# A change to a kernel

A Trainium2 kernel in raw Bass. Each change is traced through the code before it is run; then its result is given, and at the end why.

## The inputs

From the reference program:

~~~python
kernel_name = 'mk_seq_postln_d1_jaxref_r4_ca74e2'
~~~

The reference program's inputs, by name, type and shape:

~~~text
L0_attn_x: float32 [32, 512, 256]
L0_attn_Wq: float32 [256, 256]
L0_attn_bq: float32 [256]
L0_attn_Aq: float32 [8, 256]
L0_attn_Bq: float32 [256, 8]
L0_attn_Wk: float32 [256, 256]
L0_attn_bk: float32 [256]
L0_attn_Ak: float32 [8, 256]
L0_attn_Bk: float32 [256, 8]
L0_attn_Wv: float32 [256, 256]
L0_attn_bv: float32 [256]
L0_attn_Av: float32 [8, 256]
L0_attn_Bv: float32 [256, 8]
L0_attn_Wo: float32 [256, 256]
L0_attn_bo: float32 [256]
L0_attn_Ao: float32 [8, 256]
L0_attn_Bo: float32 [256, 8]
L0_ffn_ln_w: float32 [256]
L0_ffn_ln_b: float32 [256]
L0_ffn_Wqkv: float32 [1536, 256]
L0_ffn_Wout_l: float32 [256, 512]
L0_ffn_rt_q: float32 [1, 256]
L0_ffn_rt_kv: float32 [1, 256]
L0_ffn_gamma: float32 [256]
L0_ffn_Wq: float32 [512, 256]
L0_ffn_Wkv: float32 [1024, 256]
L0_ffn_Wout_h: float32 [256, 512]
L0_ffn_null_kv: float32 [2, 8, 64]
L0_ffn_null_q: float32 [256]
~~~

## The kernel

This version passes the check below. Parts that the changes do not touch are left out, as marked.

~~~python
import math
from contextlib import ExitStack
import concourse.bass as bass
from concourse import mybir
F32 = mybir.dt.float32
BF16 = mybir.dt.bfloat16
F32R = mybir.dt.float32r
HI, LO = 0, 1
ALU = mybir.AluOpType
ACT = mybir.ActivationFunctionType
AX = mybir.AxisListType
P = 128
NB = 32
S = 512
E = 256
T = S // P
C = E // P
# ... lines 18 to 25 left out
IN2 = H2 * D2
M2 = IN2 // P
W2H = D2 + 1
WIN = 64
# ... lines 30 to 94 left out
def seq(tensor, n):
    return tensor[n:n + 1, :, :] if isinstance(n, int) else tensor[bass.ds(n, 1), :, :]
def block_kernel(nc, x, xT, wq, wk, wv, wo, aq, ak, av, ao, bq_, bk_, bv_, bo_,
# ... lines 98 to 100 left out
    with ctx:
        def sb(name, shape, dt=F32):
            return ctx.enter_context(nc.sbuf_tensor(name, shape, dt))
        def sem(name):
            return ctx.enter_context(nc.semaphore(name))
        def dram(name, shape, dt=F32):
            return nc.dram_tensor(name, shape, dt, kind="Internal").ap()
        parts_d = dram("parts_d", (2, 2, 3, C * P, S), BF16)
        norm_d = dram("norm_d", (NB, P, T * E))
        light_d = dram("light_d", (NB, P, T * E))
        route_d = dram("route_d", (NB, 2 * T, P))
# ... lines 112 to 115 left out
        w_v = sb("w_v", [P, C, E]); w_o = sb("w_o", [P, C, E])
        b_q = sb("b_q", [P, C]); b_k = sb("b_k", [P, C])
        b_v = sb("b_v", [P, E]); b_o = sb("b_o", [P, E])
        lnw = sb("lnw", [P, C]); lnb = sb("lnb", [P, C]); gam = sb("gam", [P, C])
        rt = sb("rt", [P, 2, E])
# ... lines 121 to 134 stand in the diff
        s_shift_in = [step_sem(f"s_shift_in{g}") for g in range(G1)]
        s_s2 = step_sem("s_s2"); s_p = step_sem("s_p")
        s_pv = step_sem("s_pv"); s_ot = step_sem("s_ot")
# ... lines 138 to 148 stand in the diff
            lora_a = sb1("lora_a", [RANK, 4, E]); lora_b = sb1("lora_b", [RANK, 4, E])
            with nc.Block() as block:
                @block.sync
                def _(sp):
                    for n, (w, wt, a, bT) in enumerate(weights):
                        sp.dma_start(w[:, :, :], wt.rearrange("(c p) e -> p c e", p=P)).then_inc(s_w, 16)
                        sp.dma_start(lora_a[:, n, :], a).then_inc(s_w, 16)
                        sp.dma_start(lora_b[:, n, :], bT).then_inc(s_w, 16)
                    for dst, src in ((b_q, bq_), (b_k, bk_), (lnw, ln_w), (lnb, ln_b), (gam, gamma)):
                        sp.dma_start(dst[:, :], src.rearrange("(c p) -> p c", p=P),
                                     allow_slow_non_contiguous=True).then_inc(s_w, 16)
                    for dst, src in ((b_v, bv_), (b_o, bo_)):
                        sp.dma_start(dst[:, :], src.rearrange("(a e) -> a e", a=1).broadcast_to([P, E])).then_inc(s_w, 16)
                    sp.dma_start(rt[:, 0, :], rt_q.broadcast_to([P, E])).then_inc(s_w, 16)
                    sp.dma_start(rt[:, 1, :], rt_kv.broadcast_to([P, E])).then_inc(s_w, 16)
                @block.gpsimd
                def _(pool):
                    nc.gpsimd.memset(half[:, :], -0.5).then_inc(s_init, 1)
                    nc.gpsimd.memset(ident[:, :], 0.0).then_inc(s_ident, 1)
                    pool.wait_ge(s_ident, 1)
                    nc.gpsimd.affine_select(out=ident[:, :], in_=ident[:, :], compare_op=ALU.not_equal, fill=1.0,
                                            base=0, pattern=[[-1, P]], channel_multiplier=1).then_inc(s_ident, 1)
                @block.tensor
                def _(pe):
                    pe.wait_ge(s_w, 16 * 21)
                    for n in range(4):
                        for c in range(C):
                            nc.tensor.matmul(PS[:, n, c * E:(c + 1) * E], lora_a[:, n, c * P:(c + 1) * P],
                                             lora_b[:, n, :], start=True, stop=True).then_inc(s_lora, 1)
                @block.vector
                def _(dve):
                    for n, (w, _, _, _) in enumerate(weights):
                        dve.wait_ge(s_lora, C * (n + 1))
                        nc.vector.scalar_tensor_tensor(
                            out=w[:, :, :], in0=PS[:, n, :].rearrange("p (c e) -> p c e", c=C), scalar=LORA,
                            in1=w[:, :, :], op0=ALU.mult, op1=ALU.add).then_inc(s_lora_used, 1)
                    dve.wait_ge(s_lora_used, 4)
                    nc.vector.tensor_scalar(b_q[:, :], b_q[:, :], D1 ** -0.5, None, ALU.mult).then_inc(s_ready, 1)
                    dve.wait_ge(s_ready, 1)
        with ExitStack() as c1:
            def sb1(name, shape, dt=F32):
# ... lines 190 to 197 stand in the diff
            nmax = sb1("nmax", [P, H1 * T])
            shift = sb1("shift", [4 * T, 2, SHIFT, P], BF16)
            shift_r = sb1("shift_r", [4 * T, P])
# ... lines 201 to 232 stand in the diff
                @block.vector
                def _(dve):
                    for n in range(2):
                        nc.vector.memset(vx[n][:, :, :, D1:W1], 1.0).then_inc(s_init, 1)
                        nc.vector.memset(ks[n][DEEP:DEEP + SHIFT, :, :], 1.0).then_inc(s_init, 1)
# ... lines 238 to 243 stand in the diff
                    for m in range(16):
                        for k in range(4):
                            for name in tiles_of(m, k, has):
                                at[f, name] = len(tiles)
                                tiles.append(TAKEN_BY[name.split()[0]](name))
                def full(f, name):
                    return at[f, name] + 1
                def taken(f, name):
                    return at_place(at[f, name])
# ... lines 253 to 260 left out
                with nc.Block() as block:
                    @block.sync
                    def _(sp):
                        for f, (p, par, has) in enumerate(phases):
                            loads, nexts, curs, prevs = (before(f, piece) for piece in ("load", "next", "cur", "prev"))
                            def stack(group, to):
                                for n, (dst, which) in enumerate(((qs[to], Q_PARTS), (ks[to], K_PARTS))):
                                    for j, m in enumerate(which):
                                        sp.dma_start(dst[D1 * j:D1 * (j + 1), 4 * group:4 * group + 4, :],
                                                     parts_d[to, n, m, 4 * D1 * group:4 * D1 * (group + 1), :]
                                                     .rearrange("(h d) s -> d h s", d=D1)).then_inc(s_stack[group], 16)
                            def shifts(group, nexts=nexts, par=par):
                                sp.wait_ge(s_shift, 4 * nexts + group + 1)
                                for m in range(SHIFT):
                                    sp.dma_start(qs[1 - par][DEEP + m:DEEP + m + 1, 4 * group:4 * group + 4, :]
# ... lines 276 to 285 stand in the diff
                                stack(3, 1 - par)
                            if "prev" in has:
                                if had(f, "prev"):
                                    sp.wait_ge(*taken(f - 1, "O 7"))
                                sp.dma_start(x_s[:, :, :], seq(x, p - 1).rearrange("a (t p) e -> p (a t) e", p=P)).then_inc(s_x, 16)
                            if "xT" in has:
# ... lines 292 to 324 stand in the diff
                            if "prev" in has:
                                sp.wait_ge(*taken(f, "lz 1"))
                                sp.dma_start(seq(light_d, p - 1).rearrange("a p e -> (a p) e"),
# ... lines 328 to 336 left out
                    def _(pool):
                        chain = [0]
                        def link(ins):
                            chain[0] += 1
                            ins.then_inc(s_pool, 1)
# ... lines 342 to 352 stand in the diff
                                link(pool_pow(sc[:, 1, :], sc[:, 0, :]))
                                pool.sem_inc(s_rstd, 1)
                                link(nc.gpsimd.tensor_tensor(sc[:, 2, :], sc[:, 1, :], sc[:, 1, :], ALU.mult))
                                link(nc.gpsimd.tensor_tensor(sc[:, 3, :], sc[:, 2, :], v, ALU.mult))
                                link(nc.gpsimd.tensor_scalar(sc[:, 4, :], sc[:, 3, :], EPS_LN, None, ALU.add))
                                link(pool_pow(sc[:, 5, :], sc[:, 4, :]))
                                pool.wait_ge(s_x1, T * (prevs + 1))
                                for t in range(T):
# ... lines 361 to 389 stand in the diff
                                    if "cur" in has:
                                        n = 64 * curs + 4 * m + k
                                        act.wait_ge(s_s2, n + 1)
                                        if n >= 8:
                                            act.wait_ge(s_pv, (n - 8) // 4 + 1)
                                        nc.scalar.activation(probs[:, n % 8, :], PS[:, 2 + n % 2, :], ACT.Exp).then_inc(s_p, 1)
                                        if k == 2 and m and m % 4 == 0:
                                            heads_out(m // 4 - 1)
                                    for name in tiles_of(m, k, has):
                                        kind, n = name.split()[0], int((name + " 0").split()[1])
                                        b = bank(f, name)
# ... lines 401 to 406 stand in the diff
                                            continue
                                        if TAKEN_BY[kind](name) != BY_ACT:
                                            continue
                                        act.wait_ge(c_full, full(f, name))
                                        if kind == "aT":
                                            ins = nc.scalar.activation(aT[:, n, :], b, ACT.Copy)
                                        elif kind == "qk":
                                            ins = nc.scalar.activation(qk32[:, n, :], b, ACT.Identity,
                                                                       bias=(b_q, b_k)[n // C][:, n % C:n % C + 1],
                                                                       scale=D1 ** -0.5 if n < C else 1.0)
# ... lines 417 to 426 stand in the diff
                                        elif kind == "lp":
                                            if prevs:
                                                act.wait_ge(s_vodd, 16 * prevs)
                                            ins = nc.scalar.activation(vl[:, n - 2 * M2, :, 0:D2],
# ... lines 431 to 436 stand in the diff
                                        ins.then_inc(c_act, 1)
                            if "cur" in has:
                                heads_out(3)
                    @block.vector
                    def _(dve):
                        chain = [0]
                        def link(ins):
                            chain[0] += 1
                            ins.then_inc(s_dve, 1)
                            dve.wait_ge(s_dve, chain[0])
                        for f, (p, par, has) in enumerate(phases):
                            loads, nexts, curs, prevs = (before(f, piece) for piece in ("load", "next", "cur", "prev"))
                            def parts_of_max(hg, nexts=nexts):
                                n = 68 * nexts + 17 * hg + 16
                                dve.wait_ge(s_s1, n + 1)
                                if hg >= 2:
                                    dve.wait_ge(s_shift_in[hg - 2], 48 * (nexts + 1))
                                elif nexts:
                                    dve.wait_ge(s_shift_in[hg + 2], 48 * nexts)
                                rows = PS[0:4 * T, n % 2, 0:P]
                                link(nc.vector.tensor_copy(shift[:, hg % 2, 0, :], rows))
                                nc.vector.tensor_tensor(shift_r[:, :], rows, shift[:, hg % 2, 0, :], ALU.subtract).then_inc(s_max, 1)
                                dve.wait_ge(s_max, n + 1)
                                link(nc.vector.tensor_copy(shift[:, hg % 2, 1, :], shift_r[:, :]))
                                nc.vector.tensor_tensor(shift[:, hg % 2, 2, :], shift_r[:, :], shift[:, hg % 2, 1, :],
                                                        ALU.subtract).then_inc(s_shift, 1)
                            for m in range(16):
                                for k in range(4):
# ... lines 465 to 471 left out
                                    for name in tiles_of(m, k, has):
                                        kind, n = name.split()[0], int((name + " 0").split()[1])
                                        b = bank(f, name)
                                        if kind == "S":
                                            h, j = n // 2, 2 * (n % 2)
                                            dve.wait_ge(c_full, full(f, name))
                                            nc.vector.reduce_max(nml[:, h, j:j + 2],
# ... lines 479 to 490 stand in the diff
                                                an[:, n, :].rearrange("p (h d) -> p h d", d=D1), o[:, :, 0:D1],
                                                rec[:, n, :].rearrange("p (h a) -> p h a", a=1).broadcast_to([P, H1, D1]), ALU.mult)
# ... lines 493 to 498 stand in the diff
                                                                          x_s[:, 2 * n:2 * n + 2, :], ALU.add)
                                        elif kind == "v":
                                            ins = nc.vector.tensor_tensor(
# ... lines 502 to 505 left out
                                        elif kind == "lp" and n < 2 * M2:
                                            ins = nc.vector.tensor_scalar(qkl[:, n, :], b, D2 ** -0.5 if n < M2 else 1.0, None, ALU.mult)
                                        elif kind == "lp":
                                            if prevs:
                                                dve.wait_ge(s_vodd, 16 * prevs)
# ... lines 511 to 526 stand in the diff
                                    if "prev" in has and (m, k) == (2, 0):
                                        dve.wait_ge(*taken(f, "y 1"))
                                        for t in range(T):
                                            ins = nc.vector.bn_stats(stats[:, t, :], y[:, t, :])
                                        link(ins)
                                        for t in range(T):
                                            ins = nc.vector.bn_aggr(mv[:, t, :], stats[:, t, :])
                                        ins.then_inc(s_var, 1)
# ... lines 535 to 542 stand in the diff
                                    if "prev" in has and (m, k) == (2, 3):
                                        dve.wait_ge(s_x1, T * (prevs + 1))
                                        for r in range(2):
# ... lines 546 to 553 left out
                    def _(pe):
                        for f, (p, par, has) in enumerate(phases):
                            loads, nexts, curs, prevs = (before(f, piece) for piece in ("load", "next", "cur", "prev"))
# ... lines 557 to 561 left out
                            def values(m, f=f, par=par, curs=curs):
                                hg, t = m // 4, m % 4
                                pe.wait_ge(s_p, 64 * curs + 4 * m + 4)
                                if t == 0 and (curs or hg):
                                    pe.wait_ge(s_ot, 4 * curs + hg)
# ... lines 567 to 572 left out
                            def tile(name, f=f, par=par, curs=curs, prevs=prevs):
# ... lines 574 to 586 left out
                                elif kind == "y":
                                    pe.wait_ge(*taken(f, "aT 1"))
# ... lines 589 to 604 left out
                                elif kind == "rt":
                                    pe.wait_ge(s_rt, prevs + 1)
                                    ins = nc.tensor.transpose(b[0:2 * T, 0:P], rs[:, :, :].rearrange("p r t -> p (r t)"), ident[:, :])
                                elif kind == "xl":
                                    pe.wait_ge(s_xn, 2 * T * prevs + T)
# ... lines 610 to 624 stand in the diff
                                        pe.wait_ge(*taken(f, "lp 10"))
                                        pe.wait_ge(*taken(f, "lp 11"))
                                    r, m = D2 * (h % 2), h // 2
                                    q, k = qkl[r:r + D2, m, :], qkl[r:r + D2, M2 + m, :]
# ... lines 629 to 637 left out
                                elif kind == "T":
                                    pe.wait_ge(*taken(f, f"S {n}"))
# ... lines 640 to 643 left out
                                elif kind == "O":
                                    pe.wait_ge(*taken(f, f"T {2 * n}"))
                                    pe.wait_ge(*taken(f, f"T {2 * n + 1}"))
                                    if n == 0:
                                        pe.wait_ge(s_vodd, 16 * (prevs + 1))
# ... lines 649 to 715 left out
        with ExitStack() as c2:
# ... lines 717 to 726 left out
            with nc.Block() as block:
                @block.sync
                def _(sp):
                    for r in range(2):
                        sp.dma_start(s_r[r * NB:(r + 1) * NB, :],
                                     route_d[:, r * T:(r + 1) * T, :].rearrange("b t s -> b (t s)")).then_inc(r_in, 16)
                    sp.wait_ge(r_slot, 1)
                    sp.dma_start(slot_d, slot[:, :]).then_inc(r_end, 16)
                    sp.wait_ge(r_end, 16)
                @block.scalar
                def _(act):
                    nc.scalar.preload_act_table_set("natural_log_exp_and_others")
                    with act.Fori(0, ITERS - 1) as i:
                        act.wait_ge(r_t, i * 2 + 2)
                        nc.scalar.activation(e_r[:, :], low[:, :], ACT.Exp, bias=nm[:, 0:1], accum_out=se[:, 0:1]).then_inc(r_e, 1)
                        act.wait_ge(r_e, i + 1)
                        nc.scalar.activation(ln[:, :], se[:, :], ACT.Ln).then_inc(r_l, 1)
                    act.wait_ge(r_key, 1)
                    nc.scalar.activation(score[:, :], low[:, :], ACT.Exp).then_inc(r_score, 1)
                @block.vector
                def _(dve):
                    n_dve = [0]
                    def link(ins):
                        n_dve[0] += 1
                        ins.then_inc(r_dve, 1)
                        dve.wait_ge(r_dve, n_dve[0])
# ... lines 753 to 800 left out
                def _(pe):
                    pe.wait_ge(r_slot, 2)
                    for n, src in enumerate((slot[:, :], work[:, 0, :])):
                        for t in range(T):
                            nc.tensor.transpose(PS[:, n, t * R:(t + 1) * R], src[:, t * P:(t + 1) * P],
                                                ident[0:R, 0:R]).then_inc(r_T, 1)
        with ExitStack() as c3:
# ... lines 808 to 844 left out
            with nc.Block() as block:
                @block.sync
                def _(sp):
                    for dst, src in zip([whq] + w_in, (h_q, h_k, h_v, h_out_w)):
                        sp.dma_start(dst[:, :, :], src.rearrange("(c p) e -> p c e", p=P)).then_inc(h_w, 16)
                    sp.dma_start(null_col[:, :, 0:1], null_k.rearrange("(m h) (d a) -> (h d) m a", h=2, a=1),
                                 allow_slow_non_contiguous=True).then_inc(h_w, 16)
                    sp.dma_start(nv_b[:, :, 0:D2], null_v.rearrange("(a h) d -> a h d", a=1).broadcast_to([P, H2, D2])).then_inc(h_w, 16)
                    sp.dma_start(nq_b[:, :], null_q.rearrange("(a e) -> a e", a=1).broadcast_to([P, E])).then_inc(h_w, 16)
                    sp.wait_ge(h_w, 16 * 7)
                @block.scalar
                def _(act):
                    act.wait_ge(h_w, 16 * 7)
                    act.wait_ge(h_zero, 1)
                    for src, dst in zip(w_in, (whk, whv, who)):
                        nc.scalar.activation(dst[:, HI, :, :], src[:, :, :], ACT.Copy).then_inc(h_whi, 1)
                    for par in range(2):
                        nc.scalar.activation(kh[:, par, HI, :, NKV:NKV + 2], null_col[:, :, :], ACT.Copy).then_inc(h_whi, 1)
                @block.vector
                def _(dve):
                    nc.vector.memset(null_col[:, :, 1:2], 0.0).then_inc(h_zero, 1)
                    dve.wait_ge(h_zero, 1)
                    dve.wait_ge(h_w, 16 * 7)
                    for n, (src, dst) in enumerate(zip(w_in, (whk, whv, who))):
                        dve.wait_ge(h_whi, n + 1)
                        nc.vector.tensor_tensor(dst[:, LO, :, :], src[:, :, :], dst[:, HI, :, :], ALU.subtract)
                    for par in range(2):
                        dve.wait_ge(h_whi, 4 + par)
                        nc.vector.tensor_tensor(kh[:, par, LO, :, NKV:NKV + 2], null_col[:, :, :],
                                                kh[:, par, HI, :, NKV:NKV + 2], ALU.subtract)
                @block.gpsimd
                def _(pool):
                    nc.gpsimd.iota(iota_r[:, :], [[1, NKV]], base=0, channel_multiplier=0,
                                   allow_small_or_imprecise_dtypes=True).then_inc(h_init, 1)
                    nc.gpsimd.iota(iota_c[:, :], [[1, 1]], base=0, channel_multiplier=1,
                                   allow_small_or_imprecise_dtypes=True).then_inc(h_init, 1)
                    nc.gpsimd.memset(vh[:, :, :, :, D2:W2H], 1.0).then_inc(h_init, 1)
                    nc.gpsimd.memset(nv_b[:, :, D2:W2H], 1.0).then_inc(h_init, 1)
            def run_heavy(phases):
# ... lines 884 to 889 left out
                def full(f, kind, n):
                    return at[f, kind, n] + 1
                def at_place(n):
                    return (h_act, h_dve)[tiles[n]], sum(t == tiles[n] for t in tiles[:n + 1])
                def taken(f, kind, n=0):
                    return at_place(at[f, kind, n])
                def bank(f, kind, n):
                    return PS[:, at[f, kind, n] % 8, :]
                def before(f, piece, par=None):
                    return sum(piece in has and par in (None, q) for _, q, has in phases[:f])
                def had(f, piece):
                    return f > 0 and piece in phases[f - 1][2]
# ... lines 902 to 911 stand in the diff
                    @block.sync
                    def _(sp):
                        for f, (p, par, has) in enumerate(phases):
                            if "onehot" in has:
                                if before(f - 1, "onehot") and f > 1:
                                    sp.wait_ge(h_split, before(f - 1, "onehot"))
                                sp.dma_start(norm[:, par, :, :].rearrange("p t e -> p (t e)"),
                                             batch(norm_d, p + 2)).then_inc(h_norm[par], 16)
                            if "heads" in has:
# ... lines 921 to 923 left out
                                sp.dma_start(row[:, par, :], this.broadcast_to([P, S])).then_inc(h_row[par], 16)
# ... lines 925 to 938 left out
                    def _(pool):
# ... lines 940 to 966 left out
                    def _(act):
# ... lines 968 to 1007 left out
                    def _(dve):
                        chain = [0]
                        def link(ins):
                            chain[0] += 1
                            ins.then_inc(h_link, 1)
                            dve.wait_ge(h_link, chain[0])
# ... lines 1014 to 1108 left out
                    def _(pe):
# ... lines 1110 to 1226 left out
~~~

## The check

Each version is built for the chip and then run in the instruction-level simulator with its race detector on. The run must end, and the outputs must be finite and agree with the reference within bounds. A version can fail by a data race, a semaphore race, a deadlock, NaN or inf, wrong values, a read of memory that it has not written, or a refusal by the build. The simulator fills memory that was never written with NaN and refuses most reads of bytes that still belong to an earlier tile. The race detector takes semaphore waits and drains, with what follows from them, as order. Queue order serves between TensorE's matmuls and transposes, except in the row-tile case below; on another engine it does not order a compute instruction's write after an earlier compute instruction's read, whatever the distance. It also counts as data races, when nothing orders them, two engines on one PSUM bank and 32-partition quadrant, reads included; two matmuls from different row tiles of one tiling mode into one bank and quadrant; and two Pool instructions in which different Q7 cores both read or both write the same 16 partitions, the cores being counted from each operand's start partition. A wait on an engine's compute instruction covers its earlier compute instructions. Most reads of SBUF or PSUM bytes last written under another tensor's name are refused, padding included.

## Change 1, to the kernel above

~~~diff
--- before.py
+++ after.py
@@ -121,14 +121,14 @@
         half = sb("half", [P, 4 * T])
         weights = [(w_q, wq, aq, vec_q), (w_k, wk, ak, vec_k), (w_v, wv, av, vec_v), (w_o, wo, ao, vec_o)]
         s_w = sem("s_w"); s_init = sem("s_init"); s_ident = sem("s_ident")
-        s_lora = sem("s_lora"); s_lora_used = sem("s_lora_used"); s_ready = sem("s_ready")
+        s_lora = sem("s_lora"); s_lora_used = sem("s_lora_used"); s_ready = sem("s_ready"); s_wl = sem("s_wl")
         step_sems = []
         def step_sem(name):
             step_sems.append(sem(name))
             return step_sems[-1]
         s_xT = step_sem("s_xT"); s_x = step_sem("s_x"); s_xb = step_sem("s_xb")
         s_split = step_sem("s_split")
-        s_parts = [step_sem("s_q_parts"), step_sem("s_k_parts")]
+        s_parts = [step_sem("s_parts0"), step_sem("s_parts1")]
         s_stack = [step_sem(f"s_stack{g}") for g in range(G1)]
         s_s1 = step_sem("s_s1"); s_max = step_sem("s_max")
         s_shift = step_sem("s_shift")
@@ -138,11 +138,16 @@
         c_full = step_sem("c_full")
         c_act = step_sem("c_act"); c_dve = step_sem("c_dve")
         s_var = step_sem("s_var"); s_rstd = step_sem("s_rstd"); s_x1 = step_sem("s_x1"); s_xn = step_sem("s_xn")
+        s_xhi = step_sem("s_xhi"); s_xlo = step_sem("s_xlo")
         s_rt = step_sem("s_rt"); s_lmax = step_sem("s_lmax"); s_vodd = step_sem("s_vodd")
         s_norm_out = step_sem("s_norm_out"); s_route_out = step_sem("s_route_out"); s_z_out = step_sem("s_z_out")
         s_pool = step_sem("s_pool"); s_dve = step_sem("s_dve")
         def pool_pow(out_ap, in_ap):
             return nc.gpsimd.tensor_tensor(out_ap, in_ap, half[:, 0:in_ap.shape[-1]], ALU.pow)
+        def product(out_, a, b, start, stop):
+            nc.tensor.matmul(out_, a(LO), b(HI), start=start, stop=False)
+            nc.tensor.matmul(out_, a(HI), b(LO), start=False, stop=False)
+            return nc.tensor.matmul(out_, a(HI), b(HI), start=False, stop=stop)
         with ExitStack() as c1:
             def sb1(name, shape, dt=F32):
                 return c1.enter_context(nc.sbuf_tensor(name, shape, dt))
@@ -190,8 +195,6 @@
                 return c1.enter_context(nc.sbuf_tensor(name, shape, dt))
             xT_s = [sb1(f"xT_s{n}", [P, C, S]) for n in range(2)]
             qk32 = sb1("qk32", [P, 2 * C, S])
-            rest = sb1("rest", [P, C, S])
-            parts = sb1("parts", [P, 3, C, S], BF16)
             qs = [sb1(f"qs{n}", [DEEP + SHIFT, H1, S], BF16) for n in range(2)]
             ks = [sb1(f"ks{n}", [DEEP + SHIFT, H1, S], BF16) for n in range(2)]
             vx = [sb1(f"vx{n}", [P, T, H1, W1]) for n in range(2)]
@@ -201,32 +204,40 @@
             probs = sb1("probs", [P, 8, S])
             oT = sb1("oT", [P, G1, S])
             rec = sb1("rec", [P, T, H1])
-            an = sb1("an", [P, T, E])
-            aT = sb1("aT", [P, C, S])
-            y = sb1("y", [P, T, E])
             stats = sb1("stats", [P, T, 6]); mv = sb1("mv", [P, T, 2])
             sc = sb1("sc", [P, 8, T])
             x1 = sb1("x1", [P, T, E])
             xn = sb1("xn", [P, T, E])
-            rs = sb1("rs", [P, 2, T]); rsT = sb1("rsT", [2 * T, P])
-            wl = sb1("wl", [P, C, 3 * IN2]); wlo = sb1("wlo", [P, M2, E])
+            rs = sb1("rs", [P, 2, T])
+            wl = sb1("wl", [P, 2, C, 3 * IN2], F32R); wlo = sb1("wlo", [P, M2, E])
             qkl = sb1("qkl", [P, 2 * M2, S])
+            xlT = sb1("xlT", [P, 2, C, S], F32R)
+            pl = sb1("pl", [P, T, 3 * WIN])
             vl = sb1("vl", [P, T, H2, W2H]); vodd = sb1("vodd", [WIN, T, H2, W2H])
             nml = sb1("nml", [P, H2, T])
             recl = sb1("recl", [P, H2, T])
             al = qk32
             alT = qkl[:, 0:M2, :]
             x_s = xn
-            xlT = aT
-            z = y
-            pl = y[:, :, :].rearrange("p t e -> p (t e)")[:, 0:T * 3 * WIN].rearrange("p (t c) -> p t c", t=T)
+            an = qkl[:, M2:M2 + 2, :].rearrange("p m (a e) -> p (m a) e", e=E)
+            xl32 = oT[:, 2:4, :]
+            rsT = oT[0:2 * T, 1, 0:P]
+            rms = xn
+            wl_in = probs[:, 0:6, :].rearrange("p n s -> p (n s)").rearrange("p (c e) -> p c e", c=C)
+            y = x1; z = x1
+            parts = pl[:, :, :].rearrange("p t c -> p (t c)").bitcast(BF16).rearrange("p (m s) -> p m s", m=3)
+            aT = qkl[:, 0:C, :]
             pTl = xn
             junk = qkl[:, 0:M2, :].rearrange("p m (a e) -> p (m a) e", e=E)
             with nc.Block() as block:
+                @block.scalar
+                def _(act):
+                    act.wait_ge(s_w, 16 * 25)
+                    nc.scalar.activation(wl[:, HI, :, :], wl_in, ACT.Copy).then_inc(s_wl, 1)
                 @block.sync
                 def _(sp):
-                    sp.dma_start(wl[:, :, 0:2 * IN2], l_qk.rearrange("(c p) e -> p c e", p=P)).then_inc(s_w, 16)
-                    sp.dma_start(wl[:, :, 2 * IN2:], l_v.rearrange("(c p) e -> p c e", p=P)).then_inc(s_w, 16)
+                    sp.dma_start(wl_in[:, :, 0:2 * IN2], l_qk.rearrange("(c p) e -> p c e", p=P)).then_inc(s_w, 16)
+                    sp.dma_start(wl_in[:, :, 2 * IN2:], l_v.rearrange("(c p) e -> p c e", p=P)).then_inc(s_w, 16)
                     sp.dma_start(wlo[:, :, :], l_out.rearrange("(c p) e -> p c e", p=P)).then_inc(s_w, 16)
                     sp.dma_start(xT_s[0][:, :, :], xT[0, :, :].rearrange("(c p) s -> p c s", p=P)).then_inc(s_w, 16)
                     sp.wait_ge(s_w, 16 * 25)
@@ -238,6 +249,8 @@
                     nc.vector.memset(vl[:, :, :, D2:W2H], 1.0).then_inc(s_init, 1)
                     nc.vector.memset(PS[:, PV_BANK, :], 0.0).then_inc(s_init, 1)
                     dve.wait_ge(s_init, 7)
+                    dve.wait_ge(s_wl, 1)
+                    nc.vector.tensor_tensor(wl[:, LO, :, :], wl_in, wl[:, HI, :, :], ALU.subtract)
             def run(phases):
                 tiles, at = [], {}
                 for f, (_, _, has) in enumerate(phases):
@@ -276,10 +289,10 @@
                                                  .rearrange("a h (t s) -> a (h t) s", t=T),
                                                  shift[:, group % 2, m, :]).then_inc(s_shift_in[group], 16)
                             def write_parts(n, loads=loads, par=par):
-                                sp.wait_ge(s_split, 2 * loads + n + 1)
+                                sp.wait_ge(s_split, 4 * loads + n + 1)
                                 for m in range(3):
-                                    sp.dma_start(parts_d[par, n, m, :, :].rearrange("(c p) s -> p c s", p=P),
-                                                 parts[:, m, :, :]).then_inc(s_parts[n], 16)
+                                    sp.dma_start(parts_d[par, n // C, m, (n % C) * P:(n % C + 1) * P, :],
+                                                 parts[:, m, :]).then_inc(s_parts[n % 2], 16)
                             if "next" in has:
                                 if had(f, "cur"):
                                     sp.wait_ge(s_s2, 64 * curs)
@@ -292,33 +305,39 @@
                                 if "next" in has:
                                     sp.wait_ge(c_full, full(f, "v 1"))
                                 sp.dma_start(xT_s[1 - par][:, :, :], seq(xT, p + 3).rearrange("a (c p) s -> p (a c) s", p=P)).then_inc(s_xT, 16)
+                            if "load" in has:
+                                write_parts(0)
                             if "prev" in has:
                                 sp.wait_ge(*taken(f, "rt"))
-                                sp.dma_start(seq(route_d, p - 1).rearrange("a r s -> (a r) s"), rsT[:, :]).then_inc(s_route_out, 16)
+                                sp.dma_start(seq(route_d, p - 1).rearrange("a r s -> (a r) s"), rsT).then_inc(s_route_out, 16)
                             if "next" in has:
                                 shifts(0)
                             if "load" in has:
+                                write_parts(1)
+                            if "prev" in has:
+                                sp.wait_ge(s_xn, 2 * T * (prevs + 1))
+                                sp.dma_start(seq(norm_d, p - 1).rearrange("a p e -> (a p) e"),
+                                             rms[:, :, :].rearrange("p t e -> p (t e)")).then_inc(s_norm_out, 16)
+                            if "load" in has:
                                 write_parts(0)
+                                write_parts(1)
                             if "prev" in has:
                                 for name in ("lp 10", "lp 11"):
                                     sp.wait_ge(*taken(f, name))
                                 sp.dma_start(vodd[:, :, :, :], vl[WIN:P, :, :, :]).then_inc(s_vodd, 16)
                             if "load" in has:
-                                write_parts(1)
+                                write_parts(2)
+                                write_parts(3)
                             if "next" in has:
                                 shifts(1)
                             for group in range(3):
                                 if "load" in has:
                                     if group == 0:
-                                        sp.wait_ge(s_parts[0], 48 * (loads + 1))
-                                        sp.wait_ge(s_parts[1], 48 * (loads + 1))
+                                        sp.wait_ge(s_parts[0], 96 * (loads + 1))
+                                        sp.wait_ge(s_parts[1], 96 * (loads + 1))
                                     if "cur" in has:
                                         sp.wait_ge(s_s2, 64 * curs + 16 * (group + 1))
                                     stack(group, par)
-                                if group == 0 and "prev" in has:
-                                    sp.wait_ge(s_xn, 2 * T * (prevs + 1))
-                                    sp.dma_start(seq(norm_d, p - 1).rearrange("a p e -> (a p) e"),
-                                                 an[:, :, :].rearrange("p t e -> p (t e)")).then_inc(s_norm_out, 16)
                             if "next" in has:
                                 shifts(2)
                                 shifts(3)
@@ -342,11 +361,25 @@
                             pool.wait_ge(s_pool, chain[0])
                         for f, (p, par, has) in enumerate(phases):
                             loads, nexts, curs, prevs = (before(f, piece) for piece in ("load", "next", "cur", "prev"))
+                            def split(n, f=f, loads=loads, has=has):
+                                if "load" not in has:
+                                    return
+                                pool.wait_ge(*taken(f, f"qk {n}"))
+                                chunks = 4 * loads + n
+                                if chunks:
+                                    pool.wait_ge(s_parts[(chunks - 1) % 2], 48 * ((chunks + 1) // 2))
+                                q = qk32[:, n, :]
+                                link(nc.gpsimd.tensor_copy(parts[:, 0, :], q))
+                                link(nc.gpsimd.tensor_tensor(q, q, parts[:, 0, :], ALU.subtract))
+                                link(nc.gpsimd.tensor_copy(parts[:, 1, :], q))
+                                nc.gpsimd.tensor_tensor(parts[:, 2, :], q, parts[:, 1, :], ALU.subtract).then_inc(s_split, 1)
                             if "prev" in has:
                                 pool.wait_ge(s_x, 16 * (prevs + 1))
                                 nc.gpsimd.tensor_tensor(x_s[:, :, :], x_s[:, :, :],
                                                         b_o[:, :].rearrange("p (a e) -> p a e", a=1).broadcast_to([P, T, E]),
                                                         ALU.add).then_inc(s_xb, 1)
+                            split(0)
+                            if "prev" in has:
                                 pool.wait_ge(s_var, prevs + 1)
                                 v = mv[:, :, 1]
                                 link(nc.gpsimd.tensor_scalar(sc[:, 0, :], v, EPS_LN, None, ALU.add))
@@ -361,29 +394,24 @@
                                     nc.gpsimd.tensor_scalar(xn[:, t, :], x1[:, t, :], sc[:, 5, t:t + 1], None, ALU.mult).then_inc(s_xn, 1)
                                 link(nc.gpsimd.tensor_scalar(sc[:, 6, :], sc[:, 3, :], 1e-24 / E, None, ALU.max))
                                 link(pool_pow(sc[:, 7, :], sc[:, 6, :]))
-                            if "load" in has:
-                                for n in range(2):
-                                    pool.wait_ge(*taken(f, f"qk {2 * n + 1}"))
-                                    if loads or n:
-                                        pool.wait_ge(s_parts[1 - n], 48 * (loads + n))
-                                    q = qk32[:, C * n:C * n + C, :]
-                                    r = rest[:, :, :]
-                                    link(nc.gpsimd.tensor_copy(parts[:, 0, :, :], q))
-                                    link(nc.gpsimd.tensor_tensor(r, q, parts[:, 0, :, :], ALU.subtract))
-                                    link(nc.gpsimd.tensor_copy(parts[:, 1, :, :], r))
-                                    nc.gpsimd.tensor_tensor(parts[:, 2, :, :], r, parts[:, 1, :, :],
-                                                            ALU.subtract).then_inc(s_split, 1)
+                            split(1)
                             if "prev" in has:
+                                pool.wait_ge(s_xn, 2 * T * prevs + T)
+                                pool.wait_ge(c_full, full(f, "xl 1"))
                                 for t in range(T):
-                                    nc.gpsimd.tensor_scalar(an[:, t, :], x1[:, t, :], sc[:, 7, t:t + 1], None, ALU.mult).then_inc(s_xn, 1)
+                                    nc.gpsimd.tensor_scalar(rms[:, t, :], x1[:, t, :], sc[:, 7, t:t + 1], None, ALU.mult).then_inc(s_xn, 1)
+                            split(2)
+                            split(3)
                     @block.scalar
                     def _(act):
                         for f, (p, par, has) in enumerate(phases):
                             loads, nexts, curs, prevs = (before(f, piece) for piece in ("load", "next", "cur", "prev"))
-                            def heads_out(hg, f=f, has=has, curs=curs):
+                            def heads_out(hg, f=f, has=has, curs=curs, prevs=prevs):
                                 act.wait_ge(s_pv, 16 * curs + 4 * hg + 4)
                                 if hg == 0 and "prev" in has:
                                     act.wait_ge(c_full, full(f, "tok 3"))
+                                if hg == 1 and "prev" in has:
+                                    act.wait_ge(s_route_out, 16 * (prevs + 1))
                                 nc.scalar.activation(oT[:, hg, :], PS[:, PV_BANK, :], ACT.Copy).then_inc(s_ot, 1)
                             for m in range(16):
                                 for k in range(4):
@@ -401,6 +429,9 @@
                                         if kind == "S":
                                             h, j = n // 2, 2 * (n % 2)
                                             act.wait_ge(s_lmax, 16 * prevs + n + 1)
+                                            if n == 0 and "load" in has:
+                                                act.wait_ge(s_parts[0], 96 * (loads + 1))
+                                                act.wait_ge(s_parts[1], 96 * (loads + 1))
                                             nc.scalar.activation(pl[:, j, :], b[:, 0:3 * WIN], ACT.Exp, bias=nml[:, h, j:j + 1])
                                             nc.scalar.activation(pl[:, j + 1, :], b[:, 256:256 + 3 * WIN], ACT.Exp,
                                                                  bias=nml[:, h, j + 1:j + 2]).then_inc(c_act, 1)
@@ -417,10 +448,13 @@
                                         elif kind == "rt":
                                             if prevs:
                                                 act.wait_ge(s_route_out, 16 * prevs)
-                                            ins = nc.scalar.activation(rsT[:, :], b[0:2 * T, 0:P], ACT.Copy)
+                                            ins = nc.scalar.activation(rsT, b[0:2 * T, 0:P], ACT.Copy)
                                         elif kind == "xl":
-                                            ins = nc.scalar.activation(xlT[:, n, :], b, ACT.Identity,
-                                                                       bias=lnb[:, n:n + 1], scale=lnw[:, n:n + 1])
+                                            nc.scalar.activation(xl32[:, n, :], b, ACT.Identity,
+                                                                 bias=lnb[:, n:n + 1], scale=lnw[:, n:n + 1]).then_inc(c_act, 1)
+                                            act.wait_ge(*taken(f, name))
+                                            nc.scalar.activation(xlT[:, HI, n, :], xl32[:, n, :], ACT.Copy).then_inc(s_xhi, 1)
+                                            continue
                                         elif kind == "lp" and n < 2 * M2:
                                             ins = nc.scalar.activation(qkl[:, n, :], b, ACT.Copy,
                                                                        scale=D2 ** -0.5 if n < M2 else 1.0)
@@ -431,6 +465,8 @@
                                                                        b.rearrange("p (h d) -> p h d", d=D2), ACT.Copy)
                                         elif kind == "T":
                                             j = 2 * (n % 2)
+                                            if n == 0:
+                                                act.wait_ge(s_norm_out, 16 * (prevs + 1))
                                             ins = nc.scalar.activation(pTl[:, j:j + 2, :].rearrange("p j c -> p (j c)"), b, ACT.Copy)
                                         elif kind == "lo":
                                             ins = nc.scalar.activation(alT[:, n, :], b, ACT.Copy)
@@ -479,12 +515,14 @@
                                                                  b.rearrange("p (j c) -> p j c", j=2)[:, :, 0:3 * WIN],
                                                                  AX.X, negate=True).then_inc(s_lmax, 1)
                                             continue
+                                        if kind == "xl":
+                                            dve.wait_ge(s_xhi, 2 * prevs + n + 1)
+                                            nc.vector.tensor_tensor(xlT[:, LO, n, :], xl32[:, n, :], xlT[:, HI, n, :],
+                                                                    ALU.subtract).then_inc(s_xlo, 1)
                                         if TAKEN_BY[kind](name) != BY_DVE:
                                             continue
                                         dve.wait_ge(c_full, full(f, name))
                                         if kind == "tok":
-                                            if n == 0 and prevs:
-                                                dve.wait_ge(s_norm_out, 16 * prevs)
                                             o = b.rearrange("p (h d) -> p h d", d=W1H)
                                             link(nc.vector.reciprocal(rec[:, n, :], o[:, :, D1]))
                                             ins = nc.vector.tensor_tensor(
@@ -493,6 +531,8 @@
                                         elif kind == "y":
                                             if n == 0:
                                                 dve.wait_ge(s_xb, prevs + 1)
+                                                if prevs:
+                                                    dve.wait_ge(s_xn, 2 * T * prevs)
                                                 if prevs:
                                                     dve.wait_ge(s_z_out, 16 * prevs)
                                             ins = nc.vector.tensor_tensor(y[:, 2 * n:2 * n + 2, :], b.rearrange("p (t e) -> p t e", e=E),
@@ -511,16 +551,19 @@
                                             ins = nc.vector.tensor_copy(vl[:, n - 2 * M2, :, 0:D2], b.rearrange("p (h d) -> p h d", d=D2))
                                         elif kind == "T":
                                             j = 2 * (n % 2)
+                                            if n == 1:
+                                                dve.wait_ge(s_norm_out, 16 * (prevs + 1))
                                             ins = nc.vector.tensor_copy(pTl[:, j:j + 2, :].rearrange("p j c -> p (j c)"), b)
                                         elif kind == "O":
                                             if n == 0 and "load" in has:
-                                                dve.wait_ge(s_split, 2 * loads + 2)
+                                                dve.wait_ge(s_split, 4 * loads + 4)
                                             o = b[:, 0:T * W2H].rearrange("p (t d) -> p t d", d=W2H)
                                             link(nc.vector.reciprocal(recl[:, n, :], o[:, :, D2]))
                                             ins = nc.vector.tensor_tensor(
                                                 al[:, :, n * D2:(n + 1) * D2], o[:, :, 0:D2],
                                                 recl[:, n, :].rearrange("p (t a) -> p t a", a=1).broadcast_to([P, T, D2]), ALU.mult)
                                         elif kind == "lz":
+                                            dve.wait_ge(s_xn, 2 * T * (prevs + 1))
                                             ins = nc.vector.tensor_tensor(z[:, 2 * n:2 * n + 2, :], b.rearrange("p (t e) -> p t e", e=E),
                                                                           x1[:, 2 * n:2 * n + 2, :], ALU.add)
                                         ins.then_inc(c_dve, 1)
@@ -535,8 +578,6 @@
                                     if "prev" in has and (m, k) == (2, 2):
                                         dve.wait_ge(s_rstd, prevs + 1)
                                         dve.wait_ge(s_var, prevs + 1)
-                                        if prevs:
-                                            dve.wait_ge(s_xn, 2 * T * prevs)
                                         for t in range(T):
                                             nc.vector.tensor_scalar(x1[:, t, :], y[:, t, :], mv[:, t, 0:1], sc[:, 1, t:t + 1],
                                                                     ALU.subtract, ALU.mult).then_inc(s_x1, 1)
@@ -610,15 +651,15 @@
                                     for t in range(T):
                                         ins = nc.tensor.transpose(b[:, t * P:(t + 1) * P], xn[:, t, n * P:(n + 1) * P], ident[:, :])
                                 elif kind == "lp" and n < 2 * M2:
-                                    pe.wait_ge(*taken(f, "xl 1"))
+                                    pe.wait_ge(s_xlo, 2 * (prevs + 1))
                                     for c in range(C):
-                                        ins = nc.tensor.matmul(b, wl[:, c, n * P:(n + 1) * P], xlT[:, c, :],
-                                                               start=c == 0, stop=c == C - 1)
+                                        ins = product(b, lambda part: wl[:, part, c, n * P:(n + 1) * P],
+                                                      lambda part: xlT[:, part, c, :], c == 0, c == C - 1)
                                 elif kind == "lp":
                                     t = n - 2 * M2
                                     for c in range(C):
-                                        ins = nc.tensor.matmul(b, xlT[:, c, t * P:(t + 1) * P], wl[:, c, 2 * IN2:],
-                                                               start=c == 0, stop=c == C - 1)
+                                        ins = product(b, lambda part: xlT[:, part, c, t * P:(t + 1) * P],
+                                                      lambda part: wl[:, part, c, 2 * IN2:], c == 0, c == C - 1)
                                 elif kind == "S":
                                     h, half_ = n // 2, n % 2
                                     if n == 0:
@@ -902,10 +943,6 @@
                 def high(f, kind, n):
                     order = [key for key in at if key[1] in HEAVY_SPLIT]
                     return order.index((f, kind, n)) + 1
-                def product(out_, a, b, start, stop):
-                    nc.tensor.matmul(out_, a(LO), b(HI), start=start, stop=False)
-                    nc.tensor.matmul(out_, a(HI), b(LO), start=False, stop=False)
-                    return nc.tensor.matmul(out_, a(HI), b(HI), start=False, stop=stop)
                 def batch(tensor, n):
                     return seq(tensor, n).rearrange("a p e -> (a p) e")
                 with nc.Block() as block:
~~~

### Trace

1. Hunks in order.
- Semaphores: `s_wl` is new, `s_parts` is renamed, `s_xhi` and `s_xlo` are new. `product` moves up to kernel scope.
- SBUF: `rest`, `parts`, `an`, `aT`, `y` and `rsT` lose their storage. `wl` doubles as F32R, and `xlT` and `pl` become real tensors. Views: `an`, `aT` on `qkl`; `xl32`, `rsT` on `oT`; `rms` on `xn`; `wl_in` on `probs`; `y`, `z` on `x1`; `parts` on `pl`.
- Setup block: ACT writes `wl` HI and DVE writes `wl` LO.
- Sync: `write_parts(n)` now moves one of four chunks. Its calls are rearranged and the `norm_d` store moves up.
- Pool: `split(n)` replaces the two-trip loop, and the norm goes to `rms`.
- ACT: new waits in `heads_out`, at S 0 and at T 0; `xl` becomes a two-step copy.
- DVE: `xlT` LO, moved waits at y and T, a new count in the wait at O, and a new wait at lz.
- PE: three-term products for `lp`. The heavy part drops its own `product`.

2. Shapes. The name "lp 11" is the last value tile, so 2*M2 + T - 1 = 11, giving M2 = 4 and IN2 = 512. `wl_in` has 6*512 = 3072 elements = C * 1536 = C * 3 * IN2, which agrees. `parts` views 4*192 = 768 fp32 = 1536 bf16 = 3*512, which agrees. `an` is 2*512 = 1024 = T*E. Every view fits its base.

3. Space. Removed per partition: 4096 (`rest`) + 6144 (`parts`) + 3*4096 + 512 = 23040 bytes. Added: 12288 (`wl`) + 8192 (`xlT`) + 3072 (`pl`) = 23552. Growth is 512 bytes. The other allocations are partly left out, so the total cannot be formed.

4. Setup. Does the wait for 25 transfers count right? The LoRA block waits for 16*21, and this block adds `wl_in` twice, `wlo` and `xT_s[0]`, giving 25. ACT's `act.wait_ge(s_w, 16 * 25)` therefore covers both `wl_in` loads. DVE waits `s_wl` >= 1 before reading HI. Both steps close there.

5. Split protocol on Pool, with loads = 0. `split(0)` has chunks = 0 and no `s_parts` wait; its last instruction makes `s_split` 1. `split(1)` waits `s_parts[0]` >= 48*(2//2) = 48. `split(2)` waits `s_parts[1]` >= 48*(3//2) = 48. `split(3)` waits `s_parts[0]` >= 48*(4//2) = 96. The next load's `split(0)` has chunks = 4 and waits `s_parts[1]` >= 48*(5//2) = 96. This assumes each chunk is stored exactly once: chunks 0 and 2 on semaphore 0, chunks 1 and 3 on semaphore 1, 96 each per load.

6. Is each chunk stored once on the sync queue? Reading the merged text with its context lines: `write_parts(0)` is added before the route store. After `shifts(0)` comes the added `write_parts(1)`, then the `norm_d` store. Then comes `if "load" in has:` with the kept context line `write_parts(0)` and an added `write_parts(1)`. After `vodd` come `write_parts(2)` and `write_parts(3)`. The order is 0, 1, 0, 1, 2, 3: six calls and 18 DMAs. The hunk header's 39 new lines match this reading, so the kept line is really there. Each semaphore receives 3*48 = 144 per load, not 96.

7. What does the repeated `write_parts(1)` meet? Its only wait is `sp.wait_ge(s_split, 4 * loads + n + 1)`, i.e. 2, already met by the first call. In a load phase without "prev", the sync queue holds nothing between the first `write_parts(1)` and the repeats except the repeated `write_parts(0)`, whose wait is for 1. The DMAs of the first call and of the repeat both write `parts_d[par, 0, m, 128:256, :]`. Nothing on sync waits for `s_parts[1]` in between. Under the Trainium skill's DMA page, two DMAs are not ordered by a shared queue or engine; only the completion semaphore orders them. These are two unordered DRAM writes of the same bytes.

8. What does the repeat read? Pool's `split(2)` starts `tensor_copy(parts[:, 0, :], q)` once `s_parts[1]` >= 48, which the first `write_parts(1)` alone supplies. The repeated `write_parts(0)` reads `parts[:, 0, :]` and counts on `s_parts[0]`, which `split(2)` does not wait for. A DMA read and a Pool write of the same SBUF bytes are unordered. A "prev" block in a phase only delays sync further and adds no Pool wait on those reads. The values are wrong as well: chunk 0's rows in `parts_d` are rewritten with chunk 1's or chunk 2's data.

9. Semaphores. `split(2)` waits for 48 on `s_parts[1]` while up to 96 may be in flight from two groups, so different increments can meet it. `split(3)`'s wait for 96 on `s_parts[0]` can be met by the repeat instead of chunk 2. The stack wait `96 * (loads + 1)` passes before chunk 3's store has landed. In the next load, totals of 144 make each count looser still. Surplus increments only release waits early, so no deadlock comes from this.

10. Remaining places. `xl`: ACT waits on its own count before HI, DVE waits `s_xhi` 2*prevs + n + 1, and PE waits `s_xlo` 2*(prevs+1); all agree. `rms` over `xn`: Pool waits `full(f, "xl 1")`, so the transposes have read `xn`; the T copies wait `s_norm_out`. `rsT` in `oT[.., 1, ..]`: `heads_out(1)` waits `s_route_out` 16*(prevs+1). `al` over `qk32`: O 0 waits `s_split` 4*loads + 4. `pl` over `parts`: S 0 waits `s_parts` at 96*(loads+1), which the surplus spoils again. `product` passes start only on its first term and stop only on its last.

11. Weighing. The double stores come in the first load phase and are certain in the code. The unordered `parts_d` writes and the `parts` read against Pool's overwrite exist on every schedule. The ambiguous `s_parts` wait sits at the same place and is the rival report; wrong values would follow behind both. The forecast is a data race around the repeated `write_parts(0)` and `write_parts(1)`.

Verdict before the run: it fails with a data race (chance of passing: 3 in 100).

### Result

The version failed with a data race.

~~~text
RaceCondition: Single-core race (core 0)
WRITE(parts_d) without proper synchronization with prior op WRITE(parts_d) that updates s_parts1 to 16, but this WRITE only waited on s_parts1 >= 0. Both are SDMA packets (numbered per (queue, engine) ring, over the whole run, in the order their producers registered them): prior is packets on HWDGE queue of SP (qSPDynamicHW) engines 0,1,2,3,4,5,6,7,8,9,10,11,12,13,14,15 (#29 on engine 0); current is packets on HWDGE queue of SP (qSPDynamicHW) engines 0,1,2,3,4,5,6,7,8,9,10,11,12,13,14,15 (#35 on engine 0): same ring (engine 0), but no packet from #29 up to (not including) #35 carries DMB or WB [cut]
Prior Instruction I-166 :  SP DMACopy wait:S[s_split]>=2 out=[dt.bfloat16@parts_d_set+65536:[[512, 128], [1, 512]]] in=[dt.bfloat16@pl_set:[[1536, 128], [1, 512]]] queue=qSPDynamicHW mode=Copy oob_is_err=True cce_op=AluOpType.bypass single_packet=False ant_dge_precooked=True  update:S[s_parts1]+=16
Current Instruction I-174 :  SP DMACopy wait:S[s_split]>=2 out=[dt.bfloat16@parts_d_set+65536:[[512, 128], [1, 512]]] in=[dt.bfloat16@pl_set:[[1536, 128], [1, 512]]] queue=qSPDynamicHW mode=Copy oob_is_err=True cce_op=AluOpType.bypass single_packet=False ant_dge_precooked=True  update:S[s_parts1]+=16
~~~

## Trying a fix

Steps 6 and 7 found this: I-166 and I-174 are the first and repeated `write_parts(1)`, #29 and #35 on engine 0, both waiting `s_split` >= 2. A repair must issue each chunk once; dropping the middle 0, 1 pair keeps the early calls.

~~~diff
--- before.py
+++ after.py
@@ -319,7 +319,4 @@
                                 sp.dma_start(seq(norm_d, p - 1).rearrange("a p e -> (a p) e"),
                                              rms[:, :, :].rearrange("p t e -> p (t e)")).then_inc(s_norm_out, 16)
-                            if "load" in has:
-                                write_parts(0)
-                                write_parts(1)
                             if "prev" in has:
                                 for name in ("lp 10", "lp 11"):
~~~

The order becomes 0, 1, 2, 3, so each `s_parts` semaphore gains 96 per load, as the waits in `split`, at the stack and at S 0 assume. Each chunk's store is awaited before `parts` is overwritten. The norm store follows chunk 1, whose split needs only chunk 0's store, so no cycle shows. The risk is a second fault among the many aliased buffers or the unseen space total; the remaining printed orders look closed. Chance of passing: 85 in 100.

The patched version passed the check.

The run confirms that with one call per chunk no race, deadlock or wrong value remains in the check; the patched version was not run on a chip. The patch cures the fault and gives up no part of the change: only the repeated calls go. One phrase of the forecast is too narrow: chunk 1's split "needs only chunk 0's store", but `split(1)` also waits for `qk 1`, and in a "prev" phase follows Pool's waits for `s_var` and `s_x1`.

## Why change 1 failed

The deciding rule is in the Trainium skill's "DMA: Bandwidth & Descriptors": a shared ring does not order a DMA's write after an earlier DMA's write; a wait on the earlier one's completion semaphore does. Before the change each load called `write_parts(0)` and `write_parts(1)` once.

Chunk 0's repeat overwrites its rows too, but `split(1)` waited for `s_parts[0]` >= 48 before `s_split` reached 2, so that pair of writes is ordered. A chip would be harmed: the repeat puts chunk 1's or later data there (not run).

The trace in hindsight. The forecast was right. Steps 6 and 7 decided it. Step 7 words the rule too broadly: within one ring a later packet's write does come after an earlier packet's read. For the two writes it names, its conclusion holds. The message settles that the repeated writes are met first. The Pool overwrite of step 8 and the ambiguous `s_parts` counts of step 9 are not reported. Both come from the repeats, and the patched version has neither: with one store per chunk, `split(2)` waits for chunk 1's only store and `split(3)` for chunk 2's. Step 3 left the SBUF total open because allocations are left out; the version got as far as the race run, so space was not the failure.

To carry over. When a store is cut into chunks and its calls are moved along a queue, list the calls in the merged text, kept context lines included. Check that each chunk is stored once and that the completion total per phase equals what the waits assume.
